# A change to a kernel

A Trainium2 kernel in raw Bass. Each change is traced through the code before it is run; then its result is given, and at the end why.

## The inputs

The reference program's inputs, by name, type and shape:

~~~text
x: float32 [1, 256, 256]
ctx_1024: float32 [1, 4096, 256]
mask_Bx1xS2_bk0: bool [1, 1, 4096]
mask_Bx1xSxS2_bf1: bool [1, 1, 256, 4096]
L0_xattn_W_out: float32 [256, 256]
L0_xattn_scale: float32 []
L0_xattn_log_C: float32 []
L0_attn_w_qkv: float32 [768, 256]
L0_attn_b_qkv: float32 [768]
L0_attn_qn_w: float32 [16]
L0_attn_kn_w: float32 [16]
L0_attn_w_proj: float32 [256, 256]
L0_attn_b_proj: float32 [256]
L0_ffn_weight: float32 [256, 256]
L1_xattn_Wq: float32 [256, 256]
L1_xattn_bq: float32 [256]
L1_xattn_Wk: float32 [256, 256]
L1_xattn_bk: float32 [256]
L1_xattn_Wv: float32 [256, 256]
L1_xattn_bv: float32 [256]
L1_xattn_Wo: float32 [256, 256]
L1_xattn_bo: float32 [256]
L1_attn_Wq: float32 [16, 64, 256]
L1_attn_bq: float32 [16, 64]
L1_attn_Wk: float32 [16, 64, 256]
L1_attn_bk: float32 [16, 64]
L1_attn_Wv: float32 [16, 64, 256]
L1_attn_bv: float32 [16, 64]
L1_attn_proj: float32 [1024, 256]
L1_ffn_g1: float32 [256]
L1_ffn_g2: float32 [256]
L1_ffn_Wq: float32 [256, 256]
L1_ffn_Wkc: float32 [64, 256]
L1_ffn_Wvc: float32 [64, 256]
L1_ffn_Wo: float32 [256, 256]
L1_ffn_Wr: float32 [8, 256]
L1_ffn_expert_bias: float32 [8]
L1_ffn_sW1: float32 [256, 256]
L1_ffn_sW2: float32 [256, 256]
L1_ffn_sW3: float32 [256, 256]
L1_ffn_eW1: float32 [8, 256, 256]
L1_ffn_eW2: float32 [8, 256, 256]
L1_ffn_eW3: float32 [8, 256, 256]
~~~

## The kernel

This version passes the check below. Parts that the changes do not touch are left out, as marked.

~~~python
from contextlib import ExitStack
import numpy as np
import concourse.bass as bass
from concourse import mybir
F32 = mybir.dt.float32
BF16 = mybir.dt.bfloat16
I32 = mybir.dt.int32
U8 = mybir.dt.uint8
ALU = mybir.AluOpType
ACT = mybir.ActivationFunctionType
AX = mybir.AxisListType
P = 128
S = 256
D = 256
S2 = 4096
H = 16
DH = D // H
QT = S // P
KT = D // P
NCH = S2 // P
UNIT_CH = NCH // 2
UNIT_KEYS = UNIT_CH * P
GROUP_CH = 4
GROUPS = UNIT_CH // GROUP_CH
PARTS = 3
MAXROW = 96
LOROW = MAXROW + PARTS
STACK = LOROW + DH
STACK0 = MAXROW + DH
KSPLIT = 1024
# ... lines 31 to 33 left out
E_DH = 64
# ... lines 35 to 47 left out
    def sb(self, name, shape, dt=F32):
        t = self.ctx.enter_context(self.nc.sbuf_tensor("sb_" + name, shape, dt))
        return t
    def sem(self, name):
        if name not in self.sems:
            self.sems[name] = self.ctx.enter_context(self.nc.semaphore(name))
        return self.sems[name]
class Order:
    def __init__(self, eng, sem, count):
        self.eng, self.sem, self.count = eng, sem, count
# ... lines 58 to 62 left out
def allocate(k):
    nc = k.nc
    k.kd0 = nc.dram_tensor("k_parts_l0", [8, P // DH, PARTS, DH, KSPLIT], BF16, kind="Internal").ap()
    k.kd1 = nc.dram_tensor("k_parts_l1", [H, PARTS * DH, S2], BF16, kind="Internal").ap()
    k.qd = nc.dram_tensor("q_parts", [2, PARTS, D, S], BF16, kind="Internal").ap()
    k.ps = k.ctx.enter_context(nc.psum_tensor("ps", [P, 8, 512], F32))
    k.x = k.sb("x", [P, QT, D])
    k.ident = k.sb("ident", [P, P])
    k.ident_bf = k.sb("ident_bf", [P, P], BF16)
    k.quad_sum = k.sb("quad_sum", [P, 32])
# ... lines 73 to 83 left out
    k.o_nat = k.sb("o_nat", [P, QT, D])
# ... lines 85 to 87 left out
    k.q_p = k.sb("q_p", [P, PARTS, KT, S], BF16)
    k.q_all = k.sb("q_all", [P, H, S], BF16)
    k.q_st = k.sb("q_st", [P, 2, S], BF16)
    k.k_st = k.sb("k_st", [P, 4, UNIT_KEYS], BF16)
# ... lines 92 to 94 left out
    k.probs = k.sb("probs", [P, 2, UNIT_KEYS // P, S])
    k.acc_sb = k.sb("acc_sb", [P, 2, S])
    k.rec = k.sb("rec", [P, 2, QT])
# ... lines 98 to 107 left out
    k.w1_o = k.sb("w1_o", [P, KT, D])
    k.b1_qo = k.sb("b1_qo", [P, 2, D])
    k.any_keep = k.sb("any_keep", [P, QT])
# ... lines 111 to 117 stand in the diff
    k.q_m = k.sb("q_m", [P, 2, S], BF16)
# ... lines 119 to 124 stand in the diff
    at = [0]
    def carve(n):
        at[0] += n
        return k.early[:, at[0] - n:at[0]]
# ... lines 129 to 156 left out
    k.inv = k.sb("inv", [P, 2 * H])
# ... lines 158 to 163 left out
    k.a_q = k.sb("a_q", [P, QT, D], BF16)
    k.a_qT = k.sb("a_qT", [P, KT, S], BF16)
    flat = lambda t, dims: t.rearrange(f"p {dims} -> p ({dims})")
# ... lines 167 to 172 stand in the diff
    k.kT_self = pf[:, 6144:6656].rearrange("p (t n) -> p t n", t=KT)
    k.v_self = pf[:, 6656:7680].rearrange("p (t h n) -> p t h n", t=KT, h=H)
    qa = flat(k.q_all[:, :, :], "h q").bitcast(F32)
# ... lines 176 to 178 left out
    k.e_kT = k.k_st[:, :, :].rearrange("p s n -> p (s n)").bitcast(F32)[:, 0:E_T * S].rearrange("p (t q) -> p t q", q=S)
# ... lines 180 to 243 left out
def store_q_parts(k, sp, layer):
    split, stored = k.sem("q_split"), k.sem("q_stored")
    sp.wait_ge(split, 1)
    for p in range(PARTS):
        sp.dma_start(k.qd[layer, p].rearrange("(t r) q -> r t q", t=KT), k.q_p[:, p]).then_inc(stored, 16)
Q_LOADS = 2 * PARTS + 1
def load_q_stack(k, sp, layer):
    stored, loaded = k.sem("q_stored"), k.sem("q_loaded")
    sp.wait_ge(stored, 16 * PARTS)
    rows = [(r * DH, r // 2) for r in range(2 * PARTS)] + [(LOROW, 0)]
    for row, p in rows:
        sp.dma_start(k.q_all[row:row + DH, :, :],
                     k.qd[layer, p].rearrange("(h d) q -> d h q", d=DH)).then_inc(loaded, 16)
    assert len(rows) == Q_LOADS
def load_k_unit(k, sp, kd, h, half, slot, loaded):
    ks = slice(half * UNIT_KEYS, (half + 1) * UNIT_KEYS)
    for r in range(PARTS):
        sp.dma_start(k.k_st[2 * DH * r:2 * DH * (r + 1), slot, :], kd[h, 0:2 * DH, ks]).then_inc(loaded, 16)
    sp.dma_start(k.k_st[LOROW:STACK, slot, :], kd[h, 2 * DH:3 * DH, ks]).then_inc(loaded, 16)
K_LOADS = PARTS + 1
def load_early_weights(k, sp):
# ... lines 265 to 267 left out
    sp.dma_start(k.b_qkv0[:, :], i["L0_attn_b_qkv"].unsqueeze(0).to_broadcast([P, 3 * D])).then_inc(w2, 16)
    sp.dma_start(k.b_proj0[:, :], i["L0_attn_b_proj"].unsqueeze(0).to_broadcast([P, D])).then_inc(w2, 16)
    sp.dma_start(k.w_qkn[:, 0, :], i["L0_attn_qn_w"].unsqueeze(0).to_broadcast([P, DH])).then_inc(w2, 16)
    sp.dma_start(k.w_qkn[:, 1, :], i["L0_attn_kn_w"].unsqueeze(0).to_broadcast([P, DH])).then_inc(w2, 16)
# ... lines 272 to 274 left out
    sp.dma_start(k.b1_qo[:, 0, :], i["L1_xattn_bq"].unsqueeze(0).to_broadcast([P, D])).then_inc(w2, 16)
    sp.dma_start(k.b1_qo[:, 1, :], i["L1_xattn_bo"].unsqueeze(0).to_broadcast([P, D])).then_inc(w2, 16)
    sp.dma_start(k.w_proj0[:, :, :], i["L0_attn_w_projT"].rearrange("(t p) n -> p t n", p=P)).then_inc(w2, 16)
W2_LOADS = 12
def load_ctx_pair(k, eng, n, loaded):
    eng.dma_start(k.v_pairs[:, n], k.i["ctx_by_pair"][:, n]).then_inc(loaded, 16)
# ... lines 281 to 283 left out
def load_block(k, eng, n, blk):
    eng.dma_start(blk[:, n % 3], k.i["ctxT_blocks"][n]).then_inc(k.sem(f"ctxT_in{n % 3}"), 16)
# ... lines 286 to 298 left out
def load_k0_unit(k, sp, unit, slot, loaded):
    rows = unit.rearrange("b s d n -> (s d) b n")
    dst = k.k_st[:, slot, :].rearrange("p (b n) -> p b n", n=KSPLIT)
    for r in range(PARTS):
        sp.dma_start(dst[2 * DH * r:2 * DH * (r + 1)], rows[0:2 * DH]).then_inc(loaded, 16)
    sp.dma_start(dst[MAXROW:STACK0], rows[2 * DH:3 * DH]).then_inc(loaded, 16)
# ... lines 305 to 316 left out
def stage_cross0(k):
    nc, i = k.nc, k.i
    probs = k.probs[:, :, :, :]
# ... lines 320 to 323 left out
    k_in = [k.sem(f"a_k_in{j}") for j in range(4)]
# ... lines 325 to 328 left out
    blk = late[:, PARTS * KSPLIT:2 * PARTS * KSPLIT].rearrange("p (b n) -> p b n", n=KSPLIT)
    def scores_bank(g):
        return k.ps[:, 2 * (g % 2):2 * (g % 2) + 2, :].rearrange("p b (c q) -> p (b c) q", q=S)
    def turned(n):
        return k.ps[0:STACK0, 6 + n % 2, :].bitcast(BF16)
# ... lines 334 to 343 left out
    with nc.Block() as block:
        @block.sync
        def _(sp):
# ... lines 347 to 364 left out
            def body(it, more):
                for j in range(4):
                    if more:
                        sp.wait_ge(s["scores"], it * 16 + 4 * (j + 1))
# ... lines 369 to 522 left out
        def _(pe):
            t = nc.tensor
            def turn(n):
                if n == 0:
                    pe.wait_ge(s["q_rows"], 2)
                if n >= 2:
                    pe.wait_ge(s["q_stack"], n - 1)
                for h in range(4):
                    if 4 * n + h < 2:
                        continue
                    for q in range(QT):
                        last = t.transpose(turned(n)[:, (h * QT + q) * P:(h * QT + q + 1) * P],
                                           k.q_rows[:, q * (H - 2) + 4 * n + h - 2, :], k.ident_bf[:, :])
                last.then_inc(s["q_turned"], 1)
            def qk(it, j, g, first):
                u = 4 * it + j
                if first and j == 0:
                    if g == 0:
                        pe.wait_ge(s["q_first"], 1)
                    if g % 2 == 0:
                        pe.wait_ge(first_in[g // 2], 16 * FIRST_LOADS)
                elif g == 0:
                    pe.wait_ge(k_in[j], 16 * K_LOADS * (it if j == 0 else it + 1))
                    if j % 2 == 0 and not first:
                        pe.wait_ge(s["staged"], u - 2)
                if not (first and j == 0 and g < 2):
                    pe.wait_ge(s["tanh"], 4 * u + g - 1)
                out = scores_bank(g)
                for c in range(GROUP_CH):
                    n = GROUP_CH * g + c
                    last = t.matmul(out[:, c, :], k.k_st[0:STACK0, j, n * P:(n + 1) * P], k.q_st[0:STACK0, j // 2, :],
                                    start=True, stop=True)
                last.then_inc(s["scores"], 1)
            def pv(it, j, c, first):
                b = j // 2
                if c == 0:
                    pe.wait_ge(s["exp"], 4 * it + j + 1)
                    if first:
                        if j == 0:
                            pe.wait_ge(s["keep"], 3)
                        pe.wait_ge(s["v_first"], 1 + b)
                    elif j % 2 == 0:
                        pe.wait_ge(s["o_read"], 2 * it + b - 1)
                for m in range(4):
                    ch = 4 * c + m
                    last = t.matmul(k.ps[32 * m:32 * m + 32, 4 + b, 0:S], k.v_st[:, b, (j % 2) * UNIT_CH + ch, :],
                                    probs[:, j % 2, ch, :], start=(j % 2 == 0 and c == 0), stop=(j % 2 == 1 and c == 3))
                if c == 3:
                    last.then_inc(s["pv"], 1)
            def sel(h, b):
                pe.wait_ge(s["acc_copied"], h + 1)
                for q in range(QT):
                    last = t.matmul(k.ps[:, 4 + b, S + 32 * q:S + 32 * (q + 1)], k.acc_sb[:, b, q * P:(q + 1) * P],
                                    k.quad_sum[:, :], start=True, stop=True)
                last.then_inc(s["sel"], 1)
            def project(it, j, first, second=False):
# ... lines 579 to 598 left out
                else:
                    for m in range(2):
                        ch = 2 * (j - 2) + m
# ... lines 602 to 650 left out
        def _(dve):
            v = nc.vector
            def split_k(it, j, first):
                n = 4 * it + j
                base = 6 * it + 3 * j
                src = k.ps[:, 6 + j, :]
# ... lines 657 to 690 left out
            def copy_acc(h, b):
                dve.wait_ge(s["pv"], 2 * h + 2)
                v.tensor_copy(k.acc_sb[:, b, :], k.ps[:, 4 + b, 0:S]).then_inc(s["acc_copied"], 1)
            def normalise(h, b):
                o = k.ps[:, 4 + b, S:S + 32 * QT].rearrange("p (q n) -> p q n", q=QT)
                dve.wait_ge(s["sel"], h + 1)
                v.reciprocal(k.rec[:, b, :], o[:, :, DH]).then_inc(s["rec"], 1)
                dve.wait_ge(s["rec"], h + 1)
                v.tensor_tensor(k.o_nat[:, :, bass.ds(h * DH, DH)], o[:, :, 0:DH],
                                k.rec[:, b, :].unsqueeze(2).to_broadcast([P, QT, DH]), ALU.mult).then_inc(s["o_read"], 1)
# ... lines 701 to 713 left out
            def turned_to_stack(n):
                h0 = 2 if n == 0 else 4 * n
                dve.wait_ge(s["q_turned"], n + 2)
                v.tensor_copy(k.q_all[0:STACK0, h0:4 * n + 4, :].rearrange("p h q -> p (h q)"),
                              turned(n)[:, (h0 - 4 * n) * S:4 * S]).then_inc(s["q_stack"], 1)
# ... lines 719 to 721 left out
            v.tensor_tensor(blk[:, 0], blk[:, 0], parts[:, 0, 0], ALU.subtract).then_inc(s["first_res"], 1)
# ... lines 723 to 727 left out
            v.tensor_tensor(parts[:, 0, 2], blk[:, 0], parts[:, 0, 1], ALU.subtract).then_inc(k.sem("k0_split"), 1)
# ... lines 729 to 772 left out
def keep_busy(k, n, bank, cols=2 * D):
    for _ in range(n):
        k.nc.tensor.matmul(k.ps[:, bank, 0:cols], k.ones_sq[:, :], k.w1_o[:, :, :].rearrange("p t n -> p (t n)")[:, 0:cols], start=True, stop=True)
def update_pe(k, pe, tag, src, n_k, w, turn, norm=True):
    if turn:
        transpose_rows(k, k.o_nat, 0, k.sem(tag + "_oT_ps"))
        keep_busy(k, 1, 3, D)
    pe.wait_ge(k.sem(tag + "_oT"), 1)
    rows_linear(k, src, n_k, w, None, 1, k.sem(tag + "_y"))
# ... lines 782 to 785 left out
def update_dve(k, dve, link, tag, bias, turn, norm=True):
# ... lines 787 to 800 left out
    def __init__(self, k, pairs, causal, q_of, k_of, v_of, out_of, scores, turned, interleave=1, joined=False):
# ... lines 802 to 804 left out
        self.scores, self.turned = scores, turned
# ... lines 806 to 812 left out
def small_pe(k, pe, a, ahead_of_values=None):
    t = k.nc.tensor
    s = {n: k.sem("small_" + n) for n in ("S", "exp", "pn", "PT", "PT_copied", "out")}
    def scores(n):
        heads, q = a.pairs[n]
        nk = a.tiles(q) * P
        if n >= 2:
            pe.wait_ge(s["exp"], 2 * (a.base + n - 1))
# ... lines 821 to 827 left out
    def turn(n):
        q = a.pairs[n][1]
        pe.wait_ge(s["pn"], 2 * (a.base + n + 1))
        if n >= 2:
            pe.wait_ge(s["PT_copied"], a.base + n - 1)
        for e in range(2):
            for c in range(a.tiles(q)):
                last = t.transpose(a.turned(n)[:, (2 * e + c) * P:(2 * e + c + 1) * P],
                                   k.sp_rows[:, n % 2, e, c * P:(c + 1) * P], k.ident[:, :])
        last.then_inc(s["PT"], 1)
# ... lines 838 to 859 left out
def small_act(k, act, a):
    sc = k.nc.scalar
    s = {n: k.sem("small_" + n) for n in ("max", "exp", "PT", "PT_copied", "out")}
    def copy_turned(n):
# ... lines 864 to 868 left out
        sc.activation(k.sp_T[:, n % 2, :].rearrange("p (e m) -> p e m", e=2)[:, :, 0:nk],
                      a.turned(n).rearrange("p (e m) -> p e m", e=2)[:, :, 0:nk], ACT.Copy).then_inc(s["PT_copied"], 1)
    for n, (_, q) in enumerate(a.pairs):
# ... lines 872 to 875 left out
        for e in range(2):
            sc.activation(k.sp_rows[:, n % 2, e, 0:nk], a.scores(n)[:, e, 0:nk], ACT.Exp,
                          bias=k.nmax[:, 2 * n + e:2 * n + e + 1],
                          accum_out=k.sums[:, 2 * n + e:2 * n + e + 1]).then_inc(s["exp"], 1)
# ... lines 880 to 882 left out
def small_dve(k, dve, a, beside=None):
    v = k.nc.vector
    s = {n: k.sem("small_" + n) for n in ("S", "max", "exp", "pn", "inv")}
    def row_max(n):
# ... lines 887 to 889 left out
        v.tensor_reduce(k.nmax[:, 2 * n:2 * n + 2], a.scores(n)[:, :, 0:nk], AX.X, ALU.max, negate=True).then_inc(s["max"], 1)
    row_max(0)
    row_max(1)
    for n, (_, q) in enumerate(a.pairs):
        nk = a.tiles(q) * P
        dve.wait_ge(s["exp"], 2 * (a.base + n + 1))
        v.reciprocal(k.inv[:, 2 * n:2 * n + 2], k.sums[:, 2 * n:2 * n + 2]).then_inc(s["inv"], 1)
        dve.wait_ge(s["inv"], a.base + n + 1)
        for e in range(2):
            v.tensor_scalar(k.sp_rows[:, n % 2, e, 0:nk], k.sp_rows[:, n % 2, e, 0:nk],
                            k.inv[:, 2 * n + e:2 * n + e + 1], None, ALU.mult).then_inc(s["pn"], 1)
# ... lines 901 to 904 left out
def stage_self0(k):
    nc = k.nc
    vec, sc, t = nc.vector, nc.scalar, nc.tensor
    quad = lambda h: slice(32 * (h // 2 % 4), 32 * (h // 2 % 4) + 32)
    half = lambda h: slice(64 * (h // 4 % 2), 64 * (h // 4 % 2) + 64)
    att = Small(k, [((h, h + 4), q) for h0 in (0, 2, 8, 10) for q in range(QT) for h in (h0, h0 + 1)], False,
                q_of=lambda h, q: k.q_four[half(h), h % 4, h // 8, q * P:(q + 1) * P],
                k_of=lambda h, nk: k.kT_self[half(h), h // 8, 0:nk],
                v_of=lambda h, c: k.v_self[:, c, h, :],
                out_of=lambda h, q, r: k.ps[quad(h), 4, h // 8 * S + q * P:h // 8 * S + (q + 1) * P],
                scores=lambda n: k.ps[:, 2 * (n % 2):2 * (n % 2) + 2, 0:S],
                turned=lambda n: k.ps[:, 6 + n % 2, :], joined=True)
    with nc.Block() as block:
        @block.sync
# ... lines 919 to 926 stand in the diff
        @block.gpsimd
        def _(pool):
# ... lines 929 to 931 left out
            for q in range(QT):
                pool.wait_ge(k.sem("b_qk_rows"), q + 1)
                heads = lambda a: a[:, q, :].rearrange("p (s h d) -> p s h d", s=2, d=DH)
                nc.gpsimd.tensor_tensor(heads(k.qk_w), heads(k.qk), k.w_qkn[:, :, :].unsqueeze(2).to_broadcast([P, 2, H, DH]),
# ... lines 936 to 974 left out
        def _(act):
# ... lines 976 to 980 left out
            for q in range(QT):
                act.wait_ge(k.sem("b_qk_rows"), q + 1)
                sc.activation(k.qk_sq[:, q, :], k.qk[:, q, :], ACT.Square).then_inc(k.sem("b_sq"), 1)
            mask_rows(1)
            act.wait_ge(k.sem("b_qkT"), 1)
            for e in range(2):
                sc.activation(k.q_four[:, e].rearrange("p c q -> p (c q)"), k.ps[:, 0, :], ACT.Copy, scale=k.four_mask[:, e:e + 1]).then_inc(k.sem("b_qkT_in"), 1)
            small_act(k, act, att)
        @block.vector
        def _(dve):
# ... lines 991 to 1005 left out
            for q in range(QT):
                dve.wait_ge(k.sem("b_qk"), q + 1)
                vec.tensor_tensor(k.qk[:, q, :], k.ps[:, 3 + q, :], k.b_qkv0[:, 0:2 * D], ALU.add).then_inc(k.sem("b_qk_rows"), 1)
# ... lines 1009 to 1019 left out
            vec.tensor_reduce(k.masked_f[:, :], k.mask_sum[:, :], AX.X, ALU.add).then_inc(k.sem("d_masked_sum"), 1)
            dve.wait_ge(k.sem("b_v"), 1)
            dve.wait_ge(k.sem("b_v_z"), 1)
            for e in range(2):
                of_par = lambda a: a.rearrange("p (j e d) -> p j e d", e=2, d=DH)[:, :, e, :]
                vec.tensor_tensor(k.v_self.rearrange("p t (j e) n -> p t j (e n)", e=2)[:, :, :, 48 * e:48 * e + DH],
                                  k.ps[:, 5, :].rearrange("p (t j e d) -> p t j e d", t=QT, e=2, d=DH)[:, :, :, e, :],
                                  of_par(k.b_qkv0[:, 2 * D:3 * D]).unsqueeze(1).to_broadcast([P, QT, H // 2, DH]), ALU.add).then_inc(k.sem("b_v_in"), 1)
# ... lines 1028 to 1038 left out
def split_rows1(vec, link, src, dst, done):
    n = dst.shape[1]
    pair = lambda m: dst[:, :, 2 * m * DH:2 * (m + 1) * DH].rearrange("p h (r c) -> p h r c", r=2)
    one = lambda m: dst[:, :, 2 * m * DH:2 * m * DH + DH]
    twice = src.unsqueeze(2).to_broadcast([P, n, 2, DH])
    link(vec.tensor_copy(pair(0), twice))
    link(vec.tensor_tensor(src, src, one(0), ALU.subtract))
    link(vec.tensor_copy(pair(1), twice))
    link(vec.tensor_tensor(src, src, one(1), ALU.subtract))
    link(vec.tensor_copy(dst[:, :, LOROW:STACK], one(0)))
# ... lines 1049 to 1078 stand in the diff
        body(0, True, False)
# ... lines 1080 to 1109 stand in the diff
            link = Order(pool, k.sem("pool_order"), k.pool_ordered).link
            link(g.memset(k.v_st[:, :, :, :], 0.0))
# ... lines 1112 to 1118 stand in the diff
            def m_parts(h, b):
                ops = 3 * h
                neg, res, out = k.m_neg[:, b], k.m_res[:, b], k.m_parts[:, b]
# ... lines 1122 to 1128 left out
                g.tensor_tensor(out[:, :, 2], res, out[:, :, 1], ALU.subtract).then_inc(s["m_parts"], 1)
# ... lines 1130 to 1133 left out
            m_parts(0, 0)
            m_parts(1, 1)
            pool.wait_ge(s["q_stack"], H // 4)
            with pool.Fori(1, H // 2) as it:
                stage(2 * it, 0, False)
                m_parts(2 * it, 0)
                stage(2 * it + 1, 1, False)
                m_parts(2 * it + 1, 1)
        @block.scalar
# ... lines 1143 to 1149 stand in the diff
                sc.activation(k.q_all[0:STACK, h0:4 * n + 4, :].rearrange("p h q -> p (h q)"), turned(n)[:, (h0 - 4 * n) * S:4 * S], ACT.Copy
# ... lines 1151 to 1176 stand in the diff
        @block.tensor
        def _(pe):
            t = nc.tensor
# ... lines 1180 to 1186 stand in the diff
                pe.wait_ge(s["copies"], 1)
                for h in range(4):
                    if 4 * n + h < 2:
                        continue
                    for q in range(QT):
                        last = t.transpose(turned(n)[:, (h * QT + q) * P:(h * QT + q + 1) * P],
                                           k.q_rows1[:, FIRST_ROWS + q * (H - 2) + 4 * n + h - 2, :], k.ident_bf[:, :])
                last.then_inc(s["q_turned"], 1)
# ... lines 1195 to 1251 stand in the diff
                        pe.wait_ge(s["acc_copied"], h)
                for m in range(GROUP_CH):
# ... lines 1254 to 1267 stand in the diff
                pe.wait_ge(k.sem("c_aq"), 1)
                o = k.ps[:, 2, :].bitcast(BF16)
                for q in range(QT):
                    for c in range(KT):
                        last = t.transpose(o[:, c * S + q * P:c * S + (q + 1) * P], k.a_q[:, q, c * P:(c + 1) * P], k.ident_bf[:, :])
# ... lines 1273 to 1280 left out
                keep_busy(k, 2, 6)
                pe.wait_ge(s["rows"], 1)
# ... lines 1283 to 1291 stand in the diff
                m_turn(0, 0, True)
                def body(it, first, last):
# ... lines 1294 to 1343 stand in the diff
                all_heads(True)
            with pe.Else():
                all_heads(False)
        @block.vector
        def _(dve):
            v = nc.vector
            link = Order(dve, k.sem("dve_order"), k.dve_ordered).link
# ... lines 1351 to 1367 stand in the diff
            dve.wait_ge(k.sem("c_xn0"), QT)
            link(v.tensor_reduce(k.a_scale[:, :], k.xn[:, :, :], AX.X, ALU.max, apply_absolute_value=True))
            link(v.tensor_scalar(k.a_scale[:, :], k.a_scale[:, :], 1e-8, None, ALU.add))
            link(v.reciprocal(k.a_inv[:, :], k.a_scale[:, :]))
# ... lines 1372 to 1395 left out
            for idx in range(n_m):
                m_read(0, 0, idx)
            m_all(0, 0)
            for idx in range(M_AHEAD):
# ... lines 1400 to 1416 stand in the diff
    for n, name in enumerate(("Wq", "Wk", "Wv")):
        sp.dma_start(k.e_w[:, n], i[f"L1_attn_{name}T"].rearrange("(t p) n -> p t n", p=P)).then_inc(done, 16)
# ... lines 1419 to 1421 left out
    sp.dma_start(k.e_bv, i["L1_attn_bv_row"].to_broadcast([P, 2 * E_T * E_DH])).then_inc(done, 16)
# ... lines 1423 to 1425 left out
    for half in range(2):
# ... lines 1427 to 1432 left out
    sp.dma_start(k.f_be, i["L1_ffn_expert_bias"].unsqueeze(0).to_broadcast([P, N_EXP])).then_inc(done, 16)
def rms_norm(k, dve, link, src, done):
# ... lines 1435 to 1440 left out
    for t in range(QT):
        v.tensor_scalar(k.xn[:, t, :], src[:, t, :], k.rs_y[:, t:t + 1], None, ALU.mult).then_inc(done, 1)
# ... lines 1443 to 1447 left out
def stage_self1(k):
    nc, i = k.nc, k.i
    v, sc, t = nc.vector, nc.scalar, nc.tensor
    by_two = lambda heads: [((h, h + 1), q) for h in range(0, heads, 2) for q in range(QT)]
    half = lambda h: slice(E_DH * (h % 2), E_DH * (h % 2) + E_DH)
    two_banks = lambda n: k.ps[:, 2 * (n % 2):2 * (n % 2) + 2, 0:S]
    turned = lambda n: k.ps[:, 6 + n % 2, :]
    causal = Small(k, by_two(2 * E_T), True,
# ... lines 1456 to 1459 left out
                   scores=two_banks, turned=turned, interleave=2)
    latent = Small(k, by_two(F_H), False,
# ... lines 1462 to 1465 left out
                   scores=two_banks, turned=turned)
# ... lines 1467 to 1478 left out
    with nc.Block() as block:
# ... lines 1480 to 1595 left out
        def _(act):
# ... lines 1597 to 1606 left out
            sc.activation(k.e_kT[:, 0, :], k.ps[:, 5, 0:S], ACT.Copy).then_inc(k.sem("f_qkv"), 1)
            act.wait_ge(k.sem("f_proj"), 3)
            sc.activation(k.f_v, k.ps[:, 6, 0:2 * E_DH].rearrange("p (t n) -> p t n", t=KT), ACT.Copy).then_inc(k.sem("f_qkv"), 1)
            small_act(k, act, latent)
            def gate(n):
# ... lines 1612 to 1614 left out
                sc.activation(k.f_tanh[:, n % 2, :], k.ps[:, n % 2, :], ACT.Tanh, scale=0.5).then_inc(k.sem("g_tanh"), 1)
# ... lines 1616 to 1623 left out
        def _(dve):
# ... lines 1625 to 1638 left out
            def copy_out(bank):
                dve.wait_ge(k.sem("small_out"), causal.base + 4 * (bank + 1))
                v.tensor_copy(k.e_oT.rearrange("p (b g) i c -> p b (g i c)", b=4)[:, bank, :], k.ps[:, 4 + bank % 2, :]).then_inc(k.sem("e_oT"), 1)
# ... lines 1642 to 1778 left out
~~~

## The check

Each version is built for the chip and then run in the instruction-level simulator with its race detector on. The run must end, and the outputs must be finite and agree with the reference within bounds. A version can fail by a data race, a semaphore race, a deadlock, NaN or inf, wrong values, a read of memory that it has not written, or a refusal by the build. The simulator fills memory that was never written with NaN and refuses most reads of bytes that still belong to an earlier tile.

## Change 1, to the kernel above

~~~diff
--- before.py
+++ after.py
@@ -111,7 +111,7 @@
     k.mask_sum = k.sb("mask_sum", [P, QT])
     k.masked_f = k.sb("masked_f", [P, 1])
     k.masked_i = k.sb("masked_i", [1, 1], I32)
-    k.m_blk = k.sb("m_blk", [P, 2, QT, S2 // 512])
+    k.m_blk = k.sb("m_blk", [P, 2, QT, S2 // 1024])
     k.m_neg = k.sb("m_neg", [P, 2, QT])
     k.m_res = k.sb("m_res", [P, 2, QT])
     k.m_parts = k.sb("m_parts", [P, 2, QT, PARTS], BF16)
@@ -119,6 +119,7 @@
     vf = k.v_rows[:, :, :].rearrange("p c d -> p (c d)")
     k.mask_bias = vf[:, 0:4096].bitcast(BF16).rearrange("p (t n) -> p t n", t=QT)
     k.q_rows1 = vf[:, 4096:6144].bitcast(BF16)[:, 0:QT * H * STACK].rearrange("p (h c) -> p h c", c=STACK)
+    k.k_m = vf[:, 4096:6144].bitcast(BF16).rearrange("p (b n) -> p b n", b=2)
     k.mask_u8 = vf[:, 4096:6144].bitcast(U8).rearrange("p (t n) -> p t n", t=QT)
     k.early = k.sb("early", [P, 8192])
     k.bias_rows = k.sb("bias_rows", [P, 4 * D])
@@ -167,6 +168,7 @@
     pf = flat(k.probs[:, :, :, :], "b c q")
     k.qk_w = pf[:, 0:1024].rearrange("p (t n) -> p t n", t=QT)
     k.q_four = pf[:, 1024:3072].rearrange("p (e c q) -> p e c q", e=4, c=KT)
+    k.o_raw = flat(k.q_p[:, :, :, :], "s t q").bitcast(F32)[:, 0:QT * H * (DH + 1)].rearrange("p (t h c) -> p t h c", t=QT, h=H)
     k.ones_bf = k.q_p.rearrange("p s t q -> p (s t q)")[MAXROW:LOROW, 0:1024]
     k.qk = pf[:, 4096:5120].rearrange("p (t n) -> p t n", t=QT)
     k.qk_sq = pf[:, 5120:6144].rearrange("p (t n) -> p t n", t=QT)
@@ -919,8 +921,8 @@
         def _(sp):
             sp.dma_start(k.mask_u8, k.i["mask_Bx1xSxS2_bf1"].rearrange("a b (t p) n -> p (a b t) n", p=P)).then_inc(k.sem("d_mask_in"), 16)
             for h in range(2):
-                for quarter in range(4):
-                    load_k1_quarter(k, sp, h, h, quarter, k.sem(f"d_k_in{h}{quarter}"))
+                for piece in range(3):
+                    load_k1_piece(k, sp, h, h, piece, k.sem(f"d_k_in{h}{piece}"))
             sp.dma_start(k.k_st[MAXROW:LOROW, :, :].rearrange("p s (a b) -> p (s a) b", b=1024),
                          k.ones_bf.unsqueeze(1).to_broadcast([PARTS, 8, 1024])).then_inc(k.sem("w2_in"), 16)
             sp.wait_ge(k.sem("w2_in"), 16 * (W2_LOADS + 1))
@@ -1049,30 +1051,35 @@
     vec.tensor_copy(pair(2), twice).then_inc(done, 1)
 K_LOADS1 = PARTS + 1
 QUARTER = S2 // 4
-def load_k1_quarter(k, sp, h, b, quarter, loaded):
-    src = k.kd1[h, :, quarter * QUARTER:(quarter + 1) * QUARTER]
-    dst = k.k_st[:, 2 * b + quarter // 2, quarter % 2 * QUARTER:(quarter % 2 + 1) * QUARTER]
+PIECES1 = ((0, QUARTER), (QUARTER, QUARTER), (UNIT_KEYS, UNIT_KEYS))
+def load_k1_piece(k, sp, h, b, piece, loaded):
+    key0, n = PIECES1[piece]
+    src = k.kd1[h, :, key0:key0 + n]
+    dst = k.k_st[:, 2 * b + key0 // UNIT_KEYS, key0 % UNIT_KEYS:key0 % UNIT_KEYS + n]
     for r in range(PARTS):
         sp.dma_start(dst[2 * DH * r:2 * DH * (r + 1), :], src[0:2 * DH, :]).then_inc(loaded, 16)
     sp.dma_start(dst[LOROW:STACK, :], src[2 * DH:3 * DH, :]).then_inc(loaded, 16)
 def stage_cross1(k):
     nc = k.nc
     groups = 2 * GROUPS
-    m_blocks = S2 // 512
-    n_m = QT * m_blocks
-    M_AHEAD = 4
-    ACC_BANK, M_BANK, M_BANKS = 4, 5, 3
-    SEL_TURN = n_m - M_AHEAD
+    units = 2 * groups
+    n_m = QT * S2 // 1024
+    M_AHEAD = 2
+    ACC_BANK, M_BANK, FIRST_BANK = 3, 4, 4
+    SCORE_BANKS = (0, 1, 2) + tuple((u + 1) % 3 for u in range(3, units))
+    SUM_BANK, TURN_BANK = 0, 2
+    BEFORE = {0: -2, 1: -1, 3: 1, 4: 2} | {u: u - 3 for u in range(6, units)}
+    HALF_ROWS = 64
     FIRST_ROWS = 2 * QT
     q_rest = k.xn.rearrange("p t d -> p (t d)")[:, 0:QT * (H - 2) * DH].rearrange("p (h d) -> p h d", d=DH)
     probs = k.probs[:, :, :, :].rearrange("p b (g c) q -> p (b g) c q", c=GROUP_CH)
     s = {n: k.sem("d_" + n) for n in (
         "scores", "exp", "pv", "q_staged", "v_staged", "m_scores", "m_read", "m_neg", "m_ops", "m_parts",
         "m_turned", "m_rows", "acc_copied", "sel", "rec", "o_read", "rows", "copies", "q_turned", "q_first", "q_stack")}
-    k_in = [[k.sem(f"d_k_in{b}{n}") for n in range(4)] for b in range(2)]
+    k_in = [[k.sem(f"d_k_in{b}{n}") for n in range(3)] for b in range(2)]
     qm_in = [k.sem(f"d_qm_in{b}") for b in range(2)]
-    def scores_bank(g):
-        return k.ps[:, 2 * (g % 2):2 * (g % 2) + 2, :].rearrange("p b (c q) -> p (b c) q", q=S)
+    def scores_bank(u):
+        return k.ps[:, SCORE_BANKS[u], :].rearrange("p (c q) -> p c q", q=S)
     def turned(n):
         return k.ps[0:STACK, n, :].bitcast(BF16)
     def pairs_of_heads(eng, body):
@@ -1080,30 +1087,35 @@
         with eng.Fori(1, H // 2 - 1) as it:
             body(it, False, False)
         body(H // 2 - 1, False, True)
-    def m_bank(turn):
-        return M_BANK + turn % M_BANKS
-    def m_turn_of(idx):
-        return idx - M_AHEAD if idx >= M_AHEAD else SEL_TURN + 1 + idx
-    def m_beside(it, b, n0, n1, last):
-        if n1 <= n_m - M_AHEAD:
-            exists, head, idx0 = not (last and b == 1), ((it, 1) if b == 0 else (it + 1, 0)), M_AHEAD
+    sums_of_parts = k.ps[:, SUM_BANK, 0:32 * QT].rearrange("p (q n) -> p q n", q=QT)
+    def m_banks(idx):
+        return slice(M_BANK + 2 * (idx % 2), M_BANK + 2 * (idx % 2) + 2)
+    def m_beside(it, b, n, last):
+        if n < n_m - M_AHEAD:
+            exists, head, idx = not (last and b == 1), ((it, 1) if b == 0 else (it + 1, 0)), M_AHEAD + n
         else:
-            exists, head, idx0 = not last, (it + 1, b), M_AHEAD - n_m
-        return [(head[0], head[1], idx0 + n) for n in range(n0, n1)] if exists else []
+            exists, head, idx = not last, (it + 1, b), M_AHEAD + n - n_m
+        return (head[0], head[1], idx) if exists else None
     with nc.Block() as block:
         @block.sync
         def _(sp):
             def load_q(h, b):
-                sp.dma_start(k.q_m[0:MAXROW, b, :], k.q_all[0:MAXROW, h, :]).then_inc(qm_in[b], 16)
+                for row in (0, HALF_ROWS):
+                    sp.dma_start(k.q_m[row:row + HALF_ROWS, b, :], k.q_all[0:HALF_ROWS, h, :]).then_inc(qm_in[b], 16)
+            def load_k_m(h, b):
+                for row in (HALF_ROWS, HALF_ROWS + 2 * DH):
+                    sp.dma_start(k.k_m[row:row + 2 * DH, b, :], k.kd1[h, 0:2 * DH, UNIT_KEYS:S2]).then_inc(qm_in[b], 16)
             load_late_weights(k, sp)
             sp.wait_ge(s["q_stack"], H // 4)
             with sp.Fori(1, H // 2) as it:
                 for b in range(2):
                     sp.wait_ge(s["m_read"], n_m * 2 * it + n_m * (b - 1))
                     load_q(2 * it + b, b)
-                    for quarter in range(4):
-                        sp.wait_ge(s["scores"], 16 * it - 16 + 8 * b + 2 * (quarter + 1))
-                        load_k1_quarter(k, sp, 2 * it + b, b, quarter, k_in[b][quarter])
+                    for piece in range(3):
+                        sp.wait_ge(s["scores"], 2 * units * it - 2 * units + units * b + (4, 8, 16)[piece])
+                        load_k1_piece(k, sp, 2 * it + b, b, piece, k_in[b][piece])
+                        if piece == 0:
+                            load_k_m(2 * it + b, b)
         @block.gpsimd
         def _(pool):
             g = nc.gpsimd
@@ -1112,7 +1124,7 @@
             link(g.memset(k.v_st[:, :, :, DH], 1.0))
             def stage(h, b, fresh):
                 if not fresh:
-                    pool.wait_ge(s["scores"], groups * h - groups)
+                    pool.wait_ge(s["scores"], units * h - units)
                     g.tensor_copy(k.q_st[0:STACK, b, :], k.q_all[0:STACK, h, :]).then_inc(s["q_staged"], 1)
                     pool.wait_ge(s["pv"], groups * h - groups)
                 g.tensor_copy(k.v_st[:, b, :, 0:DH], k.v_proj[:, :, bass.ds(h * DH, DH)]).then_inc(s["v_staged"], 1)
@@ -1143,7 +1155,7 @@
         def _(act):
             sc = nc.scalar
             act.wait_ge(s["q_turned"], 1)
-            sc.activation(k.q_st[0:STACK, :, :].rearrange("p b q -> p (b q)"), turned(ACC_BANK)[:, 0:2 * S], ACT.Copy).then_inc(s["q_first"], 1)
+            sc.activation(k.q_st[0:STACK, :, :].rearrange("p b q -> p (b q)"), turned(FIRST_BANK)[:, 0:2 * S], ACT.Copy).then_inc(s["q_first"], 1)
             for n in range(H // 4):
                 h0 = 2 if n == 0 else 4 * n
                 act.wait_ge(s["q_turned"], n + 2)
@@ -1151,26 +1163,31 @@
                               ).then_inc(s["q_stack"], 1)
             def body(it, first, last):
                 for b in range(2):
-                    for g in range(groups):
-                        n = 16 * it + 8 * b + g
-                        act.wait_ge(s["scores"], n + 1)
-                        if not (first and b == 0):
-                            act.wait_ge(s["pv"], n - groups + 1)
-                        sc.activation(probs[:, g], scores_bank(g), ACT.Exp).then_inc(s["exp"], 1)
-                        if g == 0 and not (first and b == 0):
-                            copy_acc(2 * it + b - 1, 1 - b)
+                    h = 2 * it + b
+                    if not (first and b == 0):
+                        copy_acc(h - 1, 1 - b)
+                    for u in range(units):
+                        act.wait_ge(s["scores"], units * h + u + 1)
+                        if u % 2 == 0 and not (first and b == 0):
+                            act.wait_ge(s["pv"], groups * h - groups + u // 2 + 1)
+                        sc.activation(probs[:, u // 2, 2 * (u % 2):2 * (u % 2) + 2, :], scores_bank(u), ACT.Exp).then_inc(s["exp"], 1)
+                        if u == 2 and not (first and b == 0):
+                            copy_out(h - 1)
                     if not (last and b == 1):
-                        m_rows(2 * it + b + 1, 1 - b, first and b == 0)
+                        m_rows(h + 1, 1 - b, first and b == 0)
             def m_rows(h, b, fresh=False):
                 act.wait_ge(s["m_turned"], h + 1)
                 if fresh:
                     act.wait_ge(s["q_first"], 1)
                 else:
                     act.wait_ge(s["q_staged"], h - 1)
-                sc.activation(k.q_st[MAXROW:LOROW, b, :], k.ps[MAXROW:LOROW, 0, 0:S], ACT.Copy).then_inc(s["m_rows"], 1)
+                sc.activation(k.q_st[MAXROW:LOROW, b, :], k.ps[MAXROW:LOROW, TURN_BANK, 0:S], ACT.Copy).then_inc(s["m_rows"], 1)
             def copy_acc(h, b):
                 act.wait_ge(s["pv"], groups * h + groups)
                 sc.activation(k.acc_sb[:, b, :], k.ps[:, ACC_BANK, 0:S], ACT.Copy).then_inc(s["acc_copied"], 1)
+            def copy_out(h):
+                act.wait_ge(s["sel"], h + 1)
+                sc.activation(k.o_raw[:, :, bass.ds(h, 1), :], sums_of_parts[:, :, 0:DH + 1].unsqueeze(2), ACT.Copy).then_inc(s["o_read"], 1)
             m_rows(0, 0, True)
             pairs_of_heads(act, body)
             copy_acc(H - 1, 1)
@@ -1180,7 +1197,7 @@
             def turn_first():
                 for h in range(2):
                     for q in range(QT):
-                        last = t.transpose(turned(ACC_BANK)[:, (h * QT + q) * P:(h * QT + q + 1) * P],
+                        last = t.transpose(turned(FIRST_BANK)[:, (h * QT + q) * P:(h * QT + q + 1) * P],
                                            k.q_rows1[:, q * 2 + h, :], k.ident_bf[:, :])
                 last.then_inc(s["q_turned"], 1)
             def turn(n):
@@ -1195,57 +1212,62 @@
             def m_scores(it, b, idx, masked, first, begin=False):
                 h = 2 * it + b
                 blk, q = divmod(idx, QT)
-                quarter = idx // 4
+                fresh = first and h < 2
                 if idx == 0 and begin:
                     pe.wait_ge(s["q_first"], 1)
+                    pe.wait_ge(k_in[b][2], 16 * K_LOADS1)
                 elif idx == 0:
-                    pe.wait_ge(qm_in[b], 16 * it)
+                    pe.wait_ge(qm_in[b], 64 * it)
                 if idx % 4 == 0:
-                    pe.wait_ge(k_in[b][quarter], 16 * K_LOADS1 * (it + 1))
-                bank_before = {0: -2, 1: -1, 2: -3, 3: 0, 4: 2, 5: 3, 6: 1}.get(idx, idx - M_BANKS)
-                if idx == 2 and not begin and not (first and b == 0):
-                    pe.wait_ge(s["o_read"], h - 2)
-                elif not (begin and b == 0 and idx < 3):
-                    pe.wait_ge(s["m_read"], n_m * h + bank_before + 1)
-                o = k.ps[:, m_bank(m_turn_of(idx)), :]
-                key0 = (blk % (m_blocks // 2)) * 512
-                qs = k.q_st if first and h < 2 else k.q_m
-                last = t.matmul(o, qs[0:MAXROW, b, q * P:(q + 1) * P],
-                                k.k_st[0:MAXROW, 2 * b + blk // (m_blocks // 2), key0:key0 + 512], start=True, stop=not masked)
+                    pe.wait_ge(k_in[b][idx // 4], 16 * K_LOADS1 * (it + 1))
+                if not (begin and b == 0 and idx < 2):
+                    pe.wait_ge(s["m_read"], n_m * h + idx - 1)
+                out = k.ps[:, m_banks(idx), :]
+                key, qs = slice(blk * 512, (blk + 1) * 512), slice(q * P, (q + 1) * P)
+                if fresh:
+                    for half in range(2):
+                        last = t.matmul(out[:, half, :], k.q_st[0:MAXROW, b, qs], k.k_st[0:MAXROW, 2 * b + half, key],
+                                        start=True, stop=not masked)
+                else:
+                    t.matmul(out[:, 0, :], k.q_m[0:HALF_ROWS, b, qs], k.k_st[0:HALF_ROWS, 2 * b, key], start=True, stop=not masked)
+                    last = t.matmul(out[:, 1, :], k.q_m[HALF_ROWS:P, b, qs], k.k_m[HALF_ROWS:P, b, key], start=True, stop=not masked)
                 if masked:
-                    last = t.matmul(o, k.ident_bf[:, :], k.mask_bias[:, q, blk * 512:(blk + 1) * 512], start=False, stop=True)
+                    for half in range(2):
+                        key0 = half * UNIT_KEYS + blk * 512
+                        last = t.matmul(out[:, half, :], k.ident_bf[:, :], k.mask_bias[:, q, key0:key0 + 512], start=False, stop=True)
                 last.then_inc(s["m_scores"], 1)
             def m_turn(it, b, begin=False):
                 h = 2 * it + b
                 pe.wait_ge(s["m_parts"], h + 1)
                 if not begin:
-                    pe.wait_ge(s["exp"], groups * h - 1)
+                    pe.wait_ge(s["exp"], units * h - 2)
                 for q in range(QT):
-                    last = t.matmul(k.ps[MAXROW:LOROW, 0, q * P:(q + 1) * P], k.m_parts[:, b, q, :], k.ident_bf[:, :],
+                    last = t.matmul(k.ps[MAXROW:LOROW, TURN_BANK, q * P:(q + 1) * P], k.m_parts[:, b, q, :], k.ident_bf[:, :],
                                     start=True, stop=True)
                 last.then_inc(s["m_turned"], 1)
-            def qk(it, b, g, masked, first):
-                h, j = 2 * it + b, 2 * b + g // GROUPS
-                n = groups * h + g
-                if g == 0:
+            def qk(it, b, u, masked, first):
+                h, j = 2 * it + b, 2 * b + u // groups
+                if u == 0:
                     pe.wait_ge(s["m_rows"], h + 1)
-                if g % 2 == 0:
-                    pe.wait_ge(k_in[b][g // 2], 16 * K_LOADS1 * (it + 1))
-                if not (first and b == 0 and g < 2):
-                    pe.wait_ge(s["exp"], n - 1)
-                out = scores_bank(g)
-                for c in range(GROUP_CH):
-                    ch = GROUP_CH * (g % GROUPS) + c
+                if u in (0, 4, 8):
+                    pe.wait_ge(k_in[b][u // 4], 16 * K_LOADS1 * (it + 1))
+                if u == 5 and not (first and b == 0):
+                    pe.wait_ge(s["o_read"], h)
+                elif u in BEFORE and (u > 1 or not (first and b == 0)):
+                    pe.wait_ge(s["exp"], units * h + BEFORE[u] + 1)
+                out = scores_bank(u)
+                for c in range(2):
+                    ch = 2 * (u % groups) + c
                     last = t.matmul(out[:, c, :], k.k_st[0:STACK, j, ch * P:(ch + 1) * P], k.q_st[0:STACK, b, :],
                                     start=True, stop=not masked)
                     if masked:
-                        ch = GROUP_CH * g + c
+                        ch = 2 * u + c
                         for q in range(QT):
                             last = t.matmul(out[:, c, q * P:(q + 1) * P], k.mask_bias[:, q, ch * P:(ch + 1) * P],
                                             k.ident_bf[:, :], start=False, stop=(q == QT - 1))
                 last.then_inc(s["scores"], 1)
             def pv(h, b, g, first):
-                pe.wait_ge(s["exp"], groups * h + g + 1)
+                pe.wait_ge(s["exp"], units * h + 2 * g + 2)
                 if g == 0:
                     pe.wait_ge(s["v_staged"], h + 1)
                     if not first:
@@ -1254,14 +1276,11 @@
                     last = t.matmul(k.ps[32 * m:32 * m + 32, ACC_BANK, 0:S], k.v_st[:, b, GROUP_CH * g + m, :], probs[:, g, m, :],
                                     start=(g == 0), stop=(g == groups - 1))
                 last.then_inc(s["pv"], 1)
-            def sel(h, b, m_read, o_read):
+            def sel(h, b, at_end=False):
                 pe.wait_ge(s["acc_copied"], h + 1)
-                pe.wait_ge(s["m_read"], m_read)
-                if o_read is not None:
-                    pe.wait_ge(s["o_read"], o_read)
+                pe.wait_ge(s["exp"], units * H if at_end else units * h + units + 1)
                 for q in range(QT):
-                    last = t.matmul(k.ps[:, m_bank(SEL_TURN), 32 * q:32 * (q + 1)], k.acc_sb[:, b, q * P:(q + 1) * P],
-                                    k.quad_sum[:, :], start=True, stop=True)
+                    last = t.matmul(sums_of_parts[:, q, :], k.acc_sb[:, b, q * P:(q + 1) * P], k.quad_sum[:, :], start=True, stop=True)
                 last.then_inc(s["sel"], 1)
             def all_heads(masked):
                 keep_busy(k, 4, 6, D)
@@ -1283,9 +1302,9 @@
                 turn_first()
                 for idx in range(n_m):
                     m_scores(0, 0, idx, masked, True, True)
-                    if idx in (10, 13):
-                        turn(2 * (idx // 3) - 6)
-                        turn(2 * (idx // 3) - 5)
+                    if idx in (4, 6):
+                        turn(idx - 4)
+                        turn(idx - 3)
                 for idx in range(M_AHEAD):
                     m_scores(0, 1, idx, masked, True, True)
                 pe.wait_ge(s["q_stack"], H // 4)
@@ -1294,50 +1313,53 @@
                     for b in range(2):
                         h = 2 * it + b
                         behind = not (first and b == 0)
-                        before = behind and not (first and b == 1)
-                        def m_some(n0, n1):
-                            for x in m_beside(it, b, n0, n1, last):
-                                m_scores(*x, masked, first)
+                        def m_next(n):
+                            at = m_beside(it, b, n, last)
+                            if at:
+                                m_scores(*at, masked, first)
+                        m_next(0)
+                        m_next(1)
                         if behind:
-                            pv(h - 1, 1 - b, groups - 2, not before)
-                            pv(h - 1, 1 - b, groups - 1, not before)
-                        m_some(0, 1)
+                            pv(h - 1, 1 - b, groups - 2, False)
+                        if behind:
+                            pv(h - 1, 1 - b, groups - 1, False)
                         qk(it, b, 0, masked, first)
-                        m_some(1, 4)
                         qk(it, b, 1, masked, first)
-                        m_some(4, 5)
                         qk(it, b, 2, masked, first)
-                        m_some(5, 6)
+                        m_next(2)
+                        if behind:
+                            sel(h - 1, 1 - b)
+                        m_next(3)
+                        qk(it, b, 3, masked, first)
+                        qk(it, b, 4, masked, first)
+                        qk(it, b, 5, masked, first)
                         pv(h, b, 0, not behind)
                         pv(h, b, 1, not behind)
-                        m_some(6, 7)
-                        qk(it, b, 3, masked, first)
-                        m_some(7, 10)
-                        qk(it, b, 4, masked, first)
-                        m_some(10, 11)
-                        qk(it, b, 5, masked, first)
-                        m_some(11, 12)
+                        qk(it, b, 6, masked, first)
+                        m_next(4)
+                        m_next(5)
+                        qk(it, b, 7, masked, first)
+                        qk(it, b, 8, masked, first)
+                        qk(it, b, 9, masked, first)
                         pv(h, b, 2, not behind)
                         pv(h, b, 3, not behind)
-                        if behind:
-                            if last and b == 1:
-                                sel(h - 1, 1 - b, n_m * H, H - 2)
-                            else:
-                                sel(h - 1, 1 - b, n_m * (h + 1) + n_m - 2, None)
-                        m_some(12, 13)
-                        qk(it, b, 6, masked, first)
-                        m_some(13, 14)
-                        qk(it, b, 7, masked, first)
-                        m_some(14, 16)
+                        qk(it, b, 10, masked, first)
+                        qk(it, b, 11, masked, first)
+                        m_next(6)
+                        m_next(7)
+                        qk(it, b, 12, masked, first)
+                        qk(it, b, 13, masked, first)
                         pv(h, b, 4, not behind)
                         pv(h, b, 5, not behind)
+                        qk(it, b, 14, masked, first)
+                        qk(it, b, 15, masked, first)
                         if not (last and b == 1):
                             m_turn(*((it, 1) if b == 0 else (it + 1, 0)))
                 pairs_of_heads(pe, body)
                 for g in range(groups - 2, groups):
                     pv(H - 1, 1, g, False)
                 keep_busy(k, 1, 2, D)
-                sel(H - 1, 1, n_m * H, H - 1)
+                sel(H - 1, 1, True)
                 keep_busy(k, 1, 2, D)
             masked = pe.value_load(k.masked_i[0:1, 0:1], min_val=0, max_val=1)
             with pe.If(masked):
@@ -1351,17 +1373,25 @@
             def m_read(h, b, idx):
                 blk, q = divmod(idx, QT)
                 dve.wait_ge(s["m_scores"], n_m * h + idx + 1)
-                v.tensor_reduce(k.m_blk[:, b, q, blk:blk + 1], k.ps[:, m_bank(m_turn_of(idx)), :], AX.X, ALU.max).then_inc(s["m_read"], 1)
+                v.tensor_reduce(k.m_blk[:, b, q, blk:blk + 1], k.ps[:, m_banks(idx), :].rearrange("p b n -> p (b n)"), AX.X, ALU.max
+                                ).then_inc(s["m_read"], 1)
             def m_all(h, b):
                 dve.wait_ge(s["m_read"], n_m * h + n_m)
                 v.tensor_reduce(k.m_neg[:, b], k.m_blk[:, b], AX.X, ALU.max, negate=True).then_inc(s["m_neg"], 1)
-            def normalise(h, b):
-                o = k.ps[:, m_bank(SEL_TURN), 0:32 * QT].rearrange("p (q n) -> p q n", q=QT)
-                dve.wait_ge(s["sel"], h + 1)
-                v.reciprocal(k.rec[:, b, :], o[:, :, DH]).then_inc(s["rec"], 1)
-                dve.wait_ge(s["rec"], h + 1)
-                v.tensor_tensor(k.o_nat[:, :, bass.ds(h * DH, DH)], o[:, :, 0:DH],
-                                k.rec[:, b, :].unsqueeze(2).to_broadcast([P, QT, DH]), ALU.mult).then_inc(s["o_read"], 1)
+            def normalise():
+                inv = k.inv[:, :].rearrange("p (t h) -> p t h", t=QT)
+                dve.wait_ge(s["o_read"], H - 1)
+                v.reciprocal(inv[:, :, 0:H - 1], k.o_raw[:, :, 0:H - 1, DH]).then_inc(s["rec"], 1)
+                dve.wait_ge(s["rec"], 1)
+                for q in range(QT):
+                    v.tensor_tensor(k.o_nat[:, q, 0:(H - 1) * DH].rearrange("p (h d) -> p h d", d=DH), k.o_raw[:, q, 0:H - 1, 0:DH],
+                                    inv[:, q, 0:H - 1].unsqueeze(2).to_broadcast([P, H - 1, DH]), ALU.mult)
+            def normalise_last():
+                dve.wait_ge(s["sel"], H)
+                v.reciprocal(k.rec[:, 1, :], sums_of_parts[:, :, DH]).then_inc(s["rec"], 1)
+                dve.wait_ge(s["rec"], 2)
+                v.tensor_tensor(k.o_nat[:, :, (H - 1) * DH:D], sums_of_parts[:, :, 0:DH],
+                                k.rec[:, 1, :].unsqueeze(2).to_broadcast([P, QT, DH]), ALU.mult)
             dve.wait_ge(k.sem("b_y"), 1)
             link(v.tensor_tensor(k.x[:, :, :].rearrange("p t d -> p (t d)"), k.x[:, :, :].rearrange("p t d -> p (t d)"), k.ps[:, 1, :], ALU.add))
             layer_norm(k, dve, link, k.x, k.xn, k.sem("c_xn0"))
@@ -1400,17 +1430,15 @@
                 m_read(1, 1, idx)
             def body(it, first, last):
                 for b in range(2):
-                    h = 2 * it + b
-                    for mit, mb, idx in m_beside(it, b, 0, SEL_TURN, last):
-                        m_read(2 * mit + mb, mb, idx)
-                        if idx == n_m - 1:
-                            m_all(2 * mit + mb, mb)
-                    if not (first and b == 0):
-                        normalise(h - 1, 1 - b)
-                    for mit, mb, idx in m_beside(it, b, SEL_TURN, n_m, last):
-                        m_read(2 * mit + mb, mb, idx)
+                    for n in range(n_m):
+                        at = m_beside(it, b, n, last)
+                        if at:
+                            m_read(2 * at[0] + at[1], at[1], at[2])
+                            if at[2] == n_m - 1:
+                                m_all(2 * at[0] + at[1], at[1])
             pairs_of_heads(dve, body)
-            normalise(H - 1, 1)
+            normalise()
+            normalise_last()
 def load_late_weights(k, sp):
     i = k.i
     done = k.sem("e_w_in")
~~~

### Trace

1. Hunks in order.
- `m_blk` shrinks to 4 blocks per q.
- `k_m` is added, [P, 2, 2048] bf16, over `vf[:, 4096:6144]`, the bytes of `q_rows1` and `mask_u8`.
- `o_raw` is added, 544 f32 over `q_p`, which also holds `ones_bf`.
- self0 preload: 3 pieces, semaphores `d_k_in{h}{piece}`.
- `load_k1_piece`; `units` = 16, `n_m` = 8, `M_AHEAD` = 2; ACC bank 3, m banks 4-5 and 6-7, scores in banks 0-2, SUM bank 0, TURN bank 2, FIRST bank 4.
- `m_banks`, `m_beside` returns one item.
- SP: `load_q` becomes two DMAs, `load_k_m` is new, both on `qm_in[b]`; new `scores` waits.
- Pool `stage` waits `units*h - units`.
- ACT: exp per unit, `copy_acc` first, new `copy_out`, `m_rows` from TURN bank.
- PE: `turn_first`, `m_scores` with 64-row halves, `m_turn`, `qk`, `pv`, `sel`, new body order.
- DVE: two-bank `m_read`, `normalise`, `normalise_last`.

2. Shapes. `o_raw` needs 2·16·17 = 544 f32 of the 768 in `q_p`. `k_m` has 4096 bf16, 2048 per b, matching `UNIT_KEYS:S2`. `inv` is 32 = 2·16. The row tiles at partitions 0 and 64 write different banks (`out[:, 0]`, `out[:, 1]`), as the Trainium skill, PSUM page, demands of different row tiles. All fits.

3. Score banks. SCORE_BANKS for u = 0..15: 0,1,2,1,2,0,1,2,0,1,2,0,1,2,0,1. `exp` wait `16h + BEFORE[u] + 1`: u=0 waits 16h−1 (previous u=14, bank 0); u=1 waits 16h (previous u=15, bank 1); u=3 waits exp of u=1; u=4 of u=2; u≥6 of u−3, same bank. u=2 has no entry; its bank was last read by `m_rows(h)`, awaited at u=0. `m_turn(h+1)` waits 16(h+1)−2, covering exp of u=13, the last user of bank 2.

4. SUM bank 0. `sel(h-1)` waits `units*h + 1`, so exp of u=0 has read bank 0. `copy_out(h-1)` follows exp u=2 and makes `o_read` = h; `qk` u=5 waits `o_read >= h`. For h=0, u=5: the `if` fails through `first and b == 0`, and 5 is not in BEFORE, so no wait of its own. Does it overwrite bank 0 under exp u=0? `qk` u=4 waited `exp >= 3` earlier on PE, and ACT is FIFO; closed. The final `sel` waits `exp >= 256`, after `copy_out(14)`.

5. Deadlock. `sel(h-1)` needs `acc_copied >= h`; `copy_acc(h-1)` opens ACT's head h and needs `pv >= 8h`, issued before `qk` 0. Exp u needs `pv >= 8h−8+u//2+1`, from the previous head. At head h, `m_next(6)` starts head h+2, idx 0, waiting `qm_in[b] >= 64*it`. SP issues `load_q` after `m_read >= 8(h+1)` (head h, long done) and `load_k_m` after `scores >= 16h+4`, reached at `qk` 3. `k_in[b][0]` for h+2 is loaded after the same wait. idx 4 of head h+2 needs piece 1, released at `16h+8`. Piece 2 needs `16h+16`, wanted at `qk` 8 of head h+2. No cycle.

6. `qm_in` count: four DMAs of 16 per trip, 64·it at trip it. The next trip's `load_q` waits for all m reads of the earlier head, so no partial mixing meets the wait.

7. K overwrites. Piece 0 (slot 2b, keys 0:1024) is read by `qk` u=0..3, piece 1 by 4..7, piece 2 by 8..15: waits 4, 8, 16 match. `m_scores` of head h ended before `qk(h, 0)`, through `m_rows`. Fresh reads of slot 2b+1: head 0 and head 1 idx 0 wait `k_in[b][2]` under `begin`; later head 1 items follow on PE. `fresh = first and h < 2` is evaluated with it = 0 or 0+1, plain integers in the first body. Head 2's idx 0, 1 in the first body have h = 2, not fresh, wait 64.

8. `k_m` over `q_rows1`. The last readers are the `turn` transposes; SP waits `q_stack >= 4`, and `q_stack` 4 follows `q_turned >= 5`, the last transpose. `mask_u8` was consumed before `q_rows1` was written. `k_m[64:128, b]` is fully written by two 32-row DMAs; `q_m` rows 0:128 by two. Rewrites wait `m_read` of head h−2, b the same. Closed.

9. Values of the max. `q_all` rows 0:64 are q0,q0,q1,q1; `k_st` rows 0:64 are k0,k1,k0,k1, and `k_m` repeats this for the upper keys. The q2 terms drop from the max only. The max is a shift common to numerator and denominator; an error near 2^-16 relative cancels. `m_blk` index blk = idx//2 is 0..3, each over keys blk·512 and 2048+blk·512; mask offsets agree.

10. m banks. idx waits `m_read >= 8h+idx−1`, the read of idx−2, same parity, also across heads. FIRST bank 4: `turn_first` writes it, ACT copies, idx 0 waits `q_first`. Banks 6-7 at idx 1 follow `keep_busy` on PE. `turn(0..3)` write banks 0-3 after idx 4 and 6; PE waits `q_stack >= 4` before `m_turn(0)` and `pv`. Whether earlier readers of banks 0-5 are done rests on lines left out; the old code used the same banks at the same start, except that bank 4 takes m scores only later.

11. ACC bank 3. `pv(h, b, 0)` with `first` false waits `acc_copied >= h`. `pv(h-1, .., False)` has g = 6, 7, so the flag has no effect.

12. `o_raw` over `ones_bf`. The DMA reading `ones_bf` increments `w2_in`, which SP waits on in self0, an earlier block. `q_p` use in lines left out precedes `q_stack`. `copy_out` writes heads 0..14; `normalise` waits `o_read >= 15` and reads 0:15. All written.

13. DVE neighbours. `normalise`: reciprocal into `inv`, wait `rec >= 1`, then products. `normalise_last` waits `rec >= 2`. The products carry no increment; `o_read` formerly signalled `o_nat`. Its reader `transpose_rows` appears in no printed line of this block, and the block ends here; the later call that reads `o_nat` is not printed. The two products write disjoint parts of `o_nat`. `keep_busy(k, 1, 2, D)` writes bank 2 before the final `sel`: last reader is exp u=13, and `pv(15, 7)` waited `exp >= 256`. `normalise_last` reads bank 0, not bank 2.

14. `m_blk` reuse: `m_read` of head h+2 idx 0 writes `m_blk[:, b]` after `m_all(h)` read it. The chain `m_neg`, `m_parts`, `m_turn(h)`, then PE's `m_scores(h+2)` orders them. `m_all` waits for its own `m_read` count.

15. Pool `stage` waits `scores >= 16h−16`, the end of head h−2; correct for `q_st[b]`. In the first body head 1's fresh m reads of `q_st[1]` end before that.

16. Weighing. No printed line shows a fault. The riskiest new access is `load_k_m` over `q_rows1`, closed by `sp.wait_ge(s["q_stack"], H // 4)`; next is bank 0 shared by scores and sums, closed by the `o_read` wait at u=5. Residual doubt lies in the register-offset `o_raw` write and the dropped `o_read` increments. The version is expected to pass.

Verdict before the run: it passes the check (chance of passing: 66 in 100).

### Result

The version passed the check. It also gave the right result on a Trainium2 chip.

## Why change 1 passed

A near version failed with a data race:

~~~text
PsumBankConflict: PSUM bank conflict (core 0): PE WRITE(ps) and the earlier Activation READ(ps) both use PSUM bank 3, partitions 0-31, and nothing orders them: the earlier instruction is Activation instruction #262 and engine PE is only synchronized with Activation instructions through #261.
Prior Instruction I-2651 : ACT Activation wait:S[d_sel]>=1 out=[dt.float32@sb_q_p_set:[[768, 128], [272, 2], [1, 17]]] in=[dt.float32@ps_set+1792:[[4096, 128], [32, 2], [1, 17]], 0, 1, 0] func=ActivationFunctionType.Copy  update:S[d_o_read]++1
[cut]
~~~

From that version to this one (the hunks that bear on the fault; 2 others are left out):

~~~diff
--- before.py
+++ after.py
@@ -1067,6 +1067,7 @@
     M_AHEAD = 2
     ACC_BANK, M_BANK, FIRST_BANK = 3, 4, 4
-    SCORE_BANKS = (0, 1, 2) * 5 + (0,)
-    TURN_BANK = 1
+    SCORE_BANKS = (0, 1, 2) + tuple((u + 1) % 3 for u in range(3, units))
+    SUM_BANK, TURN_BANK = 0, 2
+    BEFORE = {0: -2, 1: -1, 3: 1, 4: 2} | {u: u - 3 for u in range(6, units)}
     HALF_ROWS = 64
     FIRST_ROWS = 2 * QT
@@ -1087,5 +1088,5 @@
             body(it, False, False)
         body(H // 2 - 1, False, True)
-    sums_of_parts = k.ps[:, ACC_BANK, S:S + 32 * QT].rearrange("p (q n) -> p q n", q=QT)
+    sums_of_parts = k.ps[:, SUM_BANK, 0:32 * QT].rearrange("p (q n) -> p q n", q=QT)
     def m_banks(idx):
         return slice(M_BANK + 2 * (idx % 2), M_BANK + 2 * (idx % 2) + 2)
@@ -1171,5 +1172,5 @@
                             act.wait_ge(s["pv"], groups * h - groups + u // 2 + 1)
                         sc.activation(probs[:, u // 2, 2 * (u % 2):2 * (u % 2) + 2, :], scores_bank(u), ACT.Exp).then_inc(s["exp"], 1)
-                        if u == 6 and not (first and b == 0):
+                        if u == 2 and not (first and b == 0):
                             copy_out(h - 1)
                     if not (last and b == 1):
@@ -1251,6 +1252,8 @@
                 if u in (0, 4, 8):
                     pe.wait_ge(k_in[b][u // 4], 16 * K_LOADS1 * (it + 1))
-                if not (first and b == 0 and u < 3) and u != 1:
-                    pe.wait_ge(s["exp"], units * h + (u - 2 if u != 2 else -1) if u != 0 else units * h)
+                if u == 5 and not (first and b == 0):
+                    pe.wait_ge(s["o_read"], h)
+                elif u in BEFORE and (u > 1 or not (first and b == 0)):
+                    pe.wait_ge(s["exp"], units * h + BEFORE[u] + 1)
                 out = scores_bank(u)
                 for c in range(2):
@@ -1274,8 +1277,7 @@
                                     start=(g == 0), stop=(g == groups - 1))
                 last.then_inc(s["pv"], 1)
-            def sel(h, b, fresh):
+            def sel(h, b, at_end=False):
                 pe.wait_ge(s["acc_copied"], h + 1)
-                if not fresh:
-                    pe.wait_ge(s["o_read"], h)
+                pe.wait_ge(s["exp"], units * H if at_end else units * h + units + 1)
                 for q in range(QT):
                     last = t.matmul(sums_of_parts[:, q, :], k.acc_sb[:, b, q * P:(q + 1) * P], k.quad_sum[:, :], start=True, stop=True)
~~~

The tightest place is the PSUM home of `sums_of_parts`. The Trainium skill, PSUM page, states that two engines on one bank × quadrant collide even on disjoint columns. The message applies the same rule.

The near version kept the sums in `ACC_BANK`, columns `S:S + 32 * QT`; the offset 1792 is 3·512 + 256. `copy_out(0)` (I-2651, `d_sel>=1`) ran after exp u = 6 of head 1. The PE write is not printed. It is likely `pv` g = 2, m = 0, into partitions 0-31 of bank 3. Its latest waits were `exp >= 23` (`qk` u = 9) and `exp >= 22` (`pv`). Count 23 is exp u = 6, which fits "through #261", one short of the copy. The only `o_read` wait shown sat in `sel`.

This version moves the sums to `SUM_BANK` 0, which scores leave free between u = 0 and u = 5. `sel(h - 1)` waits `exp >= 16h + 1`, so the read of u = 0 is done. `copy_out` runs at `u == 2`. The next PE write to bank 0 is `qk` u = 5, held by `pe.wait_ge(s["o_read"], h)`. The `pv` writes still go to bank 3, where `copy_acc` is now the only per-head reader, guarded by `acc_copied >= h`.

The trace in hindsight. The forecast was right. Steps 3 and 4 decided it: the bank sequence, the `exp` wait in `sel`, and the `o_read` wait at u = 5. Step 16 ranked that access second, behind `load_k_m`.

Step 10 is wrong about bank 4 in "the old code used the same banks at the same start, except that bank 4 takes m scores only later". Both versions put `turn_first` in bank 4, but the old m scores used banks 5 to 7, never 4, and opened on bank 6 (`m_turn_of(0)` = 13); the new ones open on banks 4 and 5, after `q_first`.

Steps 8 (`mask_u8`), 10, 12 (`q_p`) and 13 (block boundary) rested on left-out lines. The 2^-16 figure in step 9 was a guess. The pass and the right result on the chip show no fault in these for the tested inputs, nor in the `o_raw` write and the dropped `o_read` increments; they do not confirm the 2^-16 figure itself.

To carry over. When a change moves a small PSUM result into a bank that TensorE also writes for something else, find the next matmul into that bank × quadrant, whatever its columns. Within one block and with no barrier between them, check that it waits on the semaphore of the ScalarE or VectorE read itself, on a later compute instruction or drain of that engine, or through a chain of such waits, like the one in step 14.
